# A change to a kernel

A Trainium2 kernel in raw Bass. Each change is traced through the code before it is run; then its result is given, and at the end why.

## The inputs

From the reference program:

~~~python
kernel_name = 'mk_cond_seq_d1_seqx_r4_90f3f4'
~~~

The reference program's inputs, by name, type and shape:

~~~text
x: float32 [8, 256, 256]
cond_1024: float32 [8, 256]
mask_BxS_bf1: bool [8, 256]
L0_cond_wq: float32 [256, 256]
L0_cond_bq: float32 [256]
L0_cond_wk: float32 [256, 256]
L0_cond_bk: float32 [256]
L0_cond_wv: float32 [256, 256]
L0_cond_bv: float32 [256]
L0_cond_wo: float32 [256, 256]
L0_cond_bo: float32 [256]
L0_cond_ln1_g: float32 [256]
L0_cond_ln1_b: float32 [256]
L0_cond_ada1_w: float32 [256, 512]
L0_cond_ada1_b: float32 [512]
L0_cond_ln2_g: float32 [256]
L0_cond_ln2_b: float32 [256]
L0_cond_ada2_w: float32 [256, 512]
L0_cond_ada2_b: float32 [512]
L0_cond_ff_w1: float32 [256, 1024]
L0_cond_ff_b1: float32 [1024]
L0_cond_ff_w2: float32 [1024, 256]
L0_cond_ff_b2: float32 [256]
~~~

## The kernel

This version passes the check below. Parts that the changes do not touch are left out, as marked.

~~~python
from contextlib import ExitStack
import concourse.bass as bass
from concourse import mybir
ALU = mybir.AluOpType
ACT = mybir.ActivationFunctionType
F32 = mybir.dt.float32
F32R = mybir.dt.float32r
U8 = mybir.dt.uint8
AX_X = mybir.AxisListType.X
P = 128
B, S, H, NH = 8, 256, 256, 16
HD = H // NH
ROT = HD // 2
FF = 4 * H
CC = H // P
TT = S // P
FC = FF // P
EPS = 1e-5
SCALE = float(HD) ** -0.5
MASKED = 1e30
G4 = 4
CHUNKS = 2 * NH // 2
SLOTS = 2 * NH // G4
HALF = NH // 2
ROW_MASK = 3 * HD
ROWS_A = ROW_MASK + 1
ROW_MAX = ROWS_A
ROWS_B = ROW_MAX + 2
W_QK, W_V = 0, CC * 2 * H
W_O = W_V + CC * H
W_1 = W_O + CC * H
W_2 = W_1 + CC * FF
W_ALL = W_2 + FC * H
W_CHUNK = 1024
VECS = {}
# ... lines 36 to 40 left out
N_VEC = _at
PARTS = ((0, 0), (1, 0), (0, 1))
def block_kernel(nc, x_d, condT_d, mask_row_d, mask_col_d, weights_d, ada_d, vecs_d, rope_d,
                 bo_d, bff2_d, ident_d, out_d):
    ctx = ExitStack()
    with ctx:
        def sb(name, shape, dt=F32):
            return ctx.enter_context(nc.sbuf_tensor(name, shape, dt))
        def ps(name, shape):
            return ctx.enter_context(nc.psum_tensor(name, shape, F32))
        def sem(name):
            return ctx.enter_context(nc.semaphore(name))
        x_sb = sb("x_sb", [P, B * TT, H])
# ... lines 54 to 57 left out
        ident = sb("ident", [P, P])
# ... lines 59 to 81 left out
        v_all = sb("v_all", [P, 4, TT, H])
# ... lines 83 to 89 left out
        xn = rows_n
# ... lines 91 to 94 left out
        ps_sc = ps("ps_sc", [P, 3, 2, S])
# ... lines 96 to 98 left out
        scratch = nc.dram_tensor("scratch", [2, 2, 2, 2, P, S], F32, kind="Internal").ap()
        mask_dram = nc.dram_tensor("mask_dram", [B, S], F32, kind="Internal").ap()
        BT = 4
        NBLK = B * TT // BT
        TB = BT * P
        h2s = qs[:, :, :, :].rearrange("p a h s -> p (a h s)").rearrange(
            "p (t l c n) -> p t l c n", t=NBLK, l=2, c=CC)
        mlp_room = ks[:, :, :, :].rearrange("p a h s -> p (a h s)")
        gs = mlp_room[:, 0:2 * 2 * TB].rearrange("p (f l n) -> p f l n", f=2, l=2)
        h2_32 = rcos[:, :, :].rearrange("p a s -> p (a s)").rearrange("p (c n) -> p c n", c=CC)
        g32 = rsin[:, :, :].rearrange("p a s -> p (a s)").rearrange("p (f n) -> p f n", f=2)
        y_sb = qk32[:, :, :]
        ps_t = ps_max
        ps_f = ps_sc[:, 0:2, :, :].rearrange("p f a s -> p f (a s)")
        ps_y = ps_m2[:, :, :].rearrange("p a (i c) -> p (a i) c", i=2)
        cond_in, x_in, small_in, ada_in = sem("cond_in"), sem("x_in"), sem("small_in"), sem("ada_in")
        w_in, w_hi, w_split = sem("w_in"), sem("w_hi"), sem("w_split")
        w_first_in, w_first_hi, w_first = sem("w_first_in"), sem("w_first_hi"), sem("w_first")
        stacks_set, v_ones_set, half_set = sem("stacks_set"), sem("v_ones_set"), sem("half_set")
        mask_ready, mask_out, mod_ready, mod_added, aff_half, aff_ready = (
            sem("mask_ready"), sem("mask_out"), sem("mod_ready"), sem("mod_added"), sem("aff_half"), sem("aff_ready"))
        norm_step, xn_ready, xn_turned, h_copied, h_hi, h_lo = (
            sem("norm_step"), sem("xn_ready"), sem("xn_turned"), sem("h_copied"), sem("h_hi"), sem("h_lo"))
        bo_added = sem("bo_added")
        qk_ready, qk_copied, v_ready, v_copied, v_ones_ready = (
            sem("qk_ready"), sem("qk_copied"), sem("v_ready"), sem("v_copied"), sem("v_ones_ready"))
        cos_done, sin_done, even_rotated, odd_rotated, qk_hi, qk_lo, qk_lo_odd = (
            sem("cos_done"), sem("sin_done"), sem("even_rotated"), sem("odd_rotated"), sem("qk_hi"), sem("qk_lo"),
            sem("qk_lo_odd"))
# ... lines 128 to 130 left out
        max_scores, max_taken, max_hi, max_lo, max_turned, max_copied = (
            sem("max_scores"), sem("max_taken"), sem("max_hi"), sem("max_lo"), sem("max_turned"), sem("max_copied"))
        scores_ready, exp_done, pv_done, o_copied, o_turned = (
            sem("scores_ready"), sem("exp_done"), sem("pv_done"), sem("o_copied"), sem("o_turned"))
        den_done, o_normed, on_turned, a_copied, a_hi, a_lo, attn_ready, attn_added = (
            sem("den_done"), sem("o_normed"), sem("on_turned"), sem("a_copied"), sem("a_hi"), sem("a_lo"),
            sem("attn_ready"), sem("attn_added"))
        var_ready, rstd_ready, n2_step, xn2_ready, xn2_turned, h2_copied, h2_hi, h2_lo, bff2_added = (
            sem("var_ready"), sem("rstd_ready"), sem("n2_step"), sem("xn2_ready"), sem("xn2_turned"), sem("h2_copied"), sem("h2_hi"), sem("h2_lo"),
            sem("bff2_added"))
        f_ready, g_done, g_hi, g_lo, ff2_done, y_added, out_written = (
            sem("f_ready"), sem("g_done"), sem("g_hi"), sem("g_lo"), sem("ff2_done"), sem("y_added"),
            sem("out_written"))
        def wait(eng, s, value):
            if not isinstance(value, int) or value > 0:
                eng.wait_ge(s, value)
        def lead(eng, *counts):
            for count in counts:
                if not isinstance(count, int):
                    eng.compute_val(count)
            eng.wait_ge(stacks_set, 1)
        def has(seq):
            return not isinstance(seq, int) or 0 <= seq < B
        def at(j, *which):
            return isinstance(j, int) and j in which
        def steps(eng, step):
            for j in range(-3, 1):
                step(j, j % 2)
            with eng.Fori(0, (B - 4) // 2) as i:
                step(2 * i + 1, 1)
                step(2 * i + 2, 0)
            for j in range(B - 3, B + 1):
                step(j, j % 2)
        def vec(name, k=0):
            col = VECS[name][0] + k
            return vecs[:, col:col + 1]
        EARLY = 100
        MISC = [
            (0, "max1", 0, max_copied, 2, 2),
            (1, "o1", -1, o_normed, 2, 2),
            (EARLY + 2, "xn", 3, h_copied, 1, 1),
            (2, "on", -1, a_copied, 1, 1),
            (EARLY + 4, "qk_even", 3, qk_copied, 2, 1),
            (4, "max0", 1, max_copied, 2, 1),
            (EARLY + 5, "qk_odd", 3, qk_copied, 2, 2),
            (5, "o0", 0, o_normed, 2, 1),
            (EARLY + 6, "proj_o", -1, attn_added, 1, 1),
            (EARLY + 7, "v", 3, v_copied, 1, 1),
        ]
        BANK = {name: n % 2 for n, (_, name, *_) in enumerate(MISC)}
        def wait_bank(pe, j, index):
# ... lines 182 to 193 left out
        def _(sp):
# ... lines 195 to 216 left out
            def load_max(par, turned, half):
                lead(sp, turned)
                sp.wait_ge(max_copied, turned)
                for l in range(2):
                    sp.dma_start(qs[ROW_MAX + l:ROW_MAX + l + 1, par, half * HALF:(half + 1) * HALF, :]
                                 .bitcast(F32),
                                 mT[l * HALF:(l + 1) * HALF, half, :].bitcast(F32)
                                 ).then_inc(maxrow_in[half], 16)
            def step(j, par):
                if has(j):
                    load_max(par, 2 * j + 2, 1)
                if has(j + 1):
                    if has(j - 1):
                        lead(sp, CHUNKS * j)
                        sp.wait_ge(scores_ready, CHUNKS * j)
                    else:
                        sp.wait_ge(stacks_set, 1)
                        sp.wait_ge(mask_out, 16)
                        sp.wait_ge(scratch_written, 16 * (j + 2))
                    load_stack(1 - par, mask_dram[bass.ds(j + 1, 1), :], 1)
                if has(j + 2):
                    lead(sp, j + 3)
                    sp.wait_ge(qk_lo_odd, j + 3)
                    sp.wait_ge(qk_lo, j + 3)
                    sp.wait_ge(qk_hi, j + 3)
                    if has(j):
                        lead(sp, 80 * (j + 1))
                        sp.wait_ge(stack_in[0], 80 * (j + 1))
                        sp.wait_ge(stack_in[1], 80 * (j + 1))
                    sp.dma_start(scratch[par].rearrange("k l e p s -> p (k l e) s"),
                                 parts[:, :, :, :, :].rearrange("p k l e s -> p (k l e) s").bitcast(F32)
                                 ).then_inc(scratch_written, 16)
                    lead(sp, 16 * (j + 3))
                    sp.wait_ge(scratch_written, 16 * (j + 3))
                    if has(j):
                        lead(sp, CHUNKS * j + CHUNKS // 2)
                        sp.wait_ge(scores_ready, CHUNKS * j + CHUNKS // 2)
                    else:
                        sp.wait_ge(stacks_set, 1)
                        sp.wait_ge(mask_out, 16)
                    load_stack(par, mask_dram[bass.ds(j + 2, 1), :], 0)
                if has(j + 1):
                    load_max(1 - par, 2 * j + 3, 0)
            steps(sp, step)
            for t in range(NBLK):
                sp.wait_ge(y_added, t + 1)
                sp.dma_start(out_d[2 * t:2 * t + 2].rearrange("b (t p) c -> p (b t) c", p=P),
                             y_sb).then_inc(out_written, 16)
            sp.wait_ge(out_written, 16 * NBLK)
        @block.gpsimd
        def _(pool):
            pool.memset(qs[0:64, :, :, :].bitcast(F32), 1.0)
            pool.memset(ks[0:64, :, :, :].bitcast(F32), -1.0).then_inc(stacks_set, 1)
            pool.memset(v_ones[:], 0.0).then_inc(v_ones_set, 1)
            pool.memset(minus_half[:], -0.5).then_inc(half_set, 1)
            def split_weights(n):
# ... lines 273 to 276 left out
                pool.tensor_tensor(wts[:, 1, cols], stage[:], wts[:, 0, cols].bitcast(F32),
                                   ALU.subtract).then_inc(w_split, 1)
            def inverse_deviation(n, count):
                pool.wait_ge(var_ready, count)
                pool.tensor_tensor(rstd[:, 0:n], var_eps[:, 0:n], minus_half[:, 0:n],
                                   ALU.pow).then_inc(rstd_ready, 1)
            def step(j, par):
                if has(j + 3):
                    if at(j, -3):
                        pool.wait_ge(half_set, 1)
                    else:
                        pool.wait_ge(xn_ready, j + 3)
                    inverse_deviation(TT, j + 4)
                if has(j + 2):
                    pool.wait_ge(qk_hi, j + 3)
                    pool.tensor_tensor(parts[:, :, 1, 1, :], rcos[:, 2:4, :],
                                       parts[:, :, 0, 1, :].bitcast(F32), ALU.subtract).then_inc(qk_lo_odd, 1)
                if has(j + 3):
                    pool.wait_ge(xn_ready, j + 4)
                    if at(j, -3):
                        pool.wait_ge(small_in, 16 * 7)
                    rows = x_sb[:, bass.ds((j + 3) * TT, TT), :]
                    pool.tensor_tensor(rows, rows, bo_bc[:].unsqueeze(1).to_broadcast([P, TT, H]),
                                       ALU.add).then_inc(bo_added, 1)
                if at(j, -3, -2, -1, 0):
                    split_weights(2 + j + 3)
                if has(j + 3):
                    pool.wait_ge(qk_copied, 2 * (j + 4))
                    wait(pool, even_rotated, j + 3)
                    pool.tensor_tensor(rsin[:], qk32[:],
                                       rope[:, 1:2, :].to_broadcast([P, 4, S]),
                                       ALU.mult).then_inc(sin_done, 1)
                    pool.wait_ge(sin_done, j + 4)
                    pool.wait_ge(cos_done, j + 4)
                    pool.tensor_tensor(rcos[:, 2:4, :], rcos[:, 2:4, :], rsin[:, 0:2, :],
                                       ALU.add).then_inc(odd_rotated, 1)
                if has(j + 1):
                    if at(j, -1):
                        pool.wait_ge(v_ones_set, 1)
                    pool.wait_ge(mask_ready, 2)
                    pool.wait_ge(v_copied, j + 2)
                    wait(pool, pv_done, SLOTS * j)
                    seq = v_all[:, bass.ds((j + 1) % 4, 1), :, :].rearrange("p a t c -> p (a t) c")
                    pool.tensor_copy(v_ones[:, 1 - par, :, :, 0:HD],
                                     seq.rearrange("p t (h d) -> p t h d", d=HD))
                    m = mask_col[:, bass.ds((j + 1) * TT, TT)]
                    pool.tensor_copy(v_ones[:, 1 - par, :, :, HD:HD + 1],
                                     m.unsqueeze(2).unsqueeze(3).to_broadcast([P, TT, NH, 1])
                                     ).then_inc(v_ones_ready, 1)
            steps(pool, step)
            for t in range(NBLK):
                inverse_deviation(BT, B + t + 1)
                pool.wait_ge(xn2_ready, t + 1)
                rows = x_sb[:, t * BT:(t + 1) * BT, :]
                pool.tensor_tensor(rows, rows, bff2_bc[:].unsqueeze(1).to_broadcast([P, BT, H]),
                                   ALU.add).then_inc(bff2_added, 1)
        @block.scalar
        def _(act):
            act.dma_start(x_sb[:, 0:TT, :], x_d[0].rearrange("(t p) c -> p t c", p=P)).then_inc(x_in, 16)
            act.dma_start(stage[:], weights_d[:, 0:W_CHUNK]).then_inc(w_first_in, 16)
            act.dma_start(qk32[:, :, :].rearrange("p a s -> p (a s)"),
                          weights_d[:, W_CHUNK:2 * W_CHUNK]).then_inc(w_first_in, 16)
            def copy_max(seq, half):
                act.wait_ge(max_turned, 2 * seq + half + 1)
                wait(act, maxrow_in[half], 32 * seq)
                act.activation(mT[:, half, :], ps_m2[0:2 * HALF, BANK[f"max{half}"], 0:S], ACT.Copy).then_inc(max_copied, 1)
            def load_weights(n):
                if n == 2:
                    act.wait_ge(w_first, 2)
                else:
                    act.wait_ge(w_split, n - 2)
                act.dma_start(stage[:], weights_d[:, n * W_CHUNK:(n + 1) * W_CHUNK]).then_inc(w_in, 16)
            def copy_out(seq, g):
                act.wait_ge(pv_done, SLOTS * seq + 2 * g + 2)
                wait(act, o_turned, 2 * seq + g // 2)
                act.activation(oT[:, g, :], ps_o[:, 0:S], ACT.Copy).then_inc(o_copied, 1)
            def step(j, par):
                if at(j, -3, -2, -1, 0):
                    load_weights(2 + j + 3)
                for s in range(SLOTS):
                    if has(j):
                        wait(act, pv_done, SLOTS * j + s - 1)
                        for c in (2 * s, 2 * s + 1):
                            act.wait_ge(scores_ready, CHUNKS * j + c + 1)
                            at_head = 2 * (c % 2)
                            act.activation(pT[:, s % 2, at_head:at_head + 2, :], ps_sc[:, c % 3, :, :],
                                           ACT.Exp, scale=SCALE).then_inc(exp_done, 1)
                    if s == 0 and has(j - 1):
                        copy_out(j - 1, 3)
                    if s in (2, 4, 6) and has(j):
                        copy_out(j, s // 2 - 1)
                    if s == 0 and has(j):
                        copy_max(j, 1)
                    if s == 1 and has(j + 2):
                        act.wait_ge(even_rotated, j + 3)
                        act.wait_ge(odd_rotated, j + 3)
                        wait(act, scratch_written, 16 * (j + 2))
                        act.activation(parts[:, :, 0, :, :].rearrange("p k e s -> p e k s"),
                                       rcos[:, :, :].rearrange("p (e k) s -> p e k s", e=2),
                                       ACT.Copy).then_inc(qk_hi, 1)
                    if s == 3 and has(j - 1):
                        act.wait_ge(on_turned, j + 1)
                        wait(act, a_lo, j)
                        for c in range(CC):
                            op = act.activation(aT32[:, c, :], ps_m2[:, BANK["on"], c * S:(c + 1) * S], ACT.Identity,
                                                bias=vec("bv", c))
                        op.then_inc(a_copied, 1)
                        act.wait_ge(a_copied, j)
                        wait(act, attn_ready, j)
                        act.activation(a_s[:, 0, :, :], aT32[:], ACT.Copy).then_inc(a_hi, 1)
                    if s == 2 and has(j + 3):
                        act.wait_ge(xn_turned, j + 4)
                        if at(j, -3):
                            act.wait_ge(aff_ready, 2)
# ... lines 391 to 403 left out
                    if s in (4, 5) and has(j + 3):
# ... lines 405 to 408 left out
                        for k in range(2):
                            op = act.activation(qk32[:, 2 * e + k, :], ps_m2[:, BANK[("qk_even", "qk_odd")[e]], k * S:(k + 1) * S],
                                                ACT.Identity, bias=vec("bqk", 2 * e + k))
                        op.then_inc(qk_copied, 1)
                    if s == 7 and has(j + 3):
                        act.wait_ge(v_ready, j + 4)
                        wait(act, v_ones_ready, j)
                        if at(j, -3):
                            act.wait_ge(mask_ready, 2)
                        for t in range(TT):
                            op = act.activation(
                                v_all[:, bass.ds((j + 3) % 4, 1), t, :].rearrange("p a c -> p (a c)"),
                                ps_m2[:, BANK["v"], t * H:(t + 1) * H], ACT.Copy,
                                scale=mask_col[:, bass.ds((j + 3) * TT + t, 1)])
                        op.then_inc(v_copied, 1)
            steps(act, step)
            def copy_norm2(t):
                act.wait_ge(xn2_turned, t + 1)
                wait(act, h2_lo, t)
                for c in range(CC):
                    for b in range(2):
                        op = act.activation(h2_32[:, c, b * S:(b + 1) * S],
                                            ps_t[:, c, b * S:(b + 1) * S], ACT.Identity,
                                            scale=aff[:, 1, 0, c, bass.ds(2 * t + b, 1)],
                                            bias=aff[:, 1, 1, c, bass.ds(2 * t + b, 1)])
                op.then_inc(h2_copied, 1)
            copy_norm2(0)
            for t in range(NBLK):
                for f in range(FC):
                    act.wait_ge(f_ready, t * FC + f + 1)
                    wait(act, g_lo, t * FC + f - 1)
                    act.activation(g32[:, f % 2, :], ps_f[:, f % 2, :], ACT.Gelu,
                                   bias=vec("ff_b1", f)).then_inc(g_done, 1)
                    if f == 4 and t + 1 < NBLK:
                        copy_norm2(t + 1)
        @block.vector
        def _(dve):
            dve.sem_inc(a_lo, 1)
            dve.wait_ge(small_in, 16 * 7)
            dve.tensor_copy(mask_col[:], mask_u8[:]).then_inc(mask_ready, 1)
            dve.tensor_scalar(mask_row[:], mrow_u8[:], -1.0, MASKED, ALU.add, ALU.mult).then_inc(mask_ready, 1)
            dve.wait_ge(w_first_in, 32)
            first = (stage[:], qk32[:, :, :].rearrange("p a s -> p (a s)"))
            for n in range(2):
                dve.tensor_copy(wts[:, 0, n * W_CHUNK:(n + 1) * W_CHUNK], first[n]).then_inc(w_first_hi, 1)
            for n in range(2):
                cols = slice(n * W_CHUNK, (n + 1) * W_CHUNK)
                dve.wait_ge(w_first_hi, n + 1)
                dve.tensor_tensor(wts[:, 1, cols], first[n], wts[:, 0, cols].bitcast(F32),
                                  ALU.subtract).then_inc(w_first, 1)
            for n in range(2):
                dve.wait_ge(mod_ready, 1)
# ... lines 461 to 467 left out
                for c in range(CC):
                    dve.tensor_scalar(aff[:, n, 0, c, :], ada_mod[:, n, CC + c, :], 1.0,
                                      vec(f"ln{n + 1}_g", c), ALU.add, ALU.mult)
                    dve.tensor_scalar(aff[:, n, 1, c, :], ada_mod[:, n, CC + c, :], 1.0,
                                      vec(f"ln{n + 1}_b", c), ALU.add, ALU.mult).then_inc(aff_half, 1)
                dve.wait_ge(aff_half, CC * (n + 1))
                dve.tensor_tensor(aff[:, n, 1, :, :], aff[:, n, 1, :, :], ada_mod[:, n, 0:CC, :],
                                  ALU.add).then_inc(aff_ready, 1)
            def norm_stats(seq_tile, n, step_sem, count, rstd_before):
                for t in range(n):
                    op = dve.bn_stats(stats[:, t, :], x_sb[:, bass.ds(seq_tile + t, 1), :].rearrange(
                        "p a c -> p (a c)"))
                op.then_inc(step_sem, 1)
                lead(dve)
                dve.wait_ge(step_sem, count + 1)
                for t in range(n):
                    op = dve.bn_aggr(mv[:, t, :], stats[:, t, :])
                op.then_inc(step_sem, 1)
                dve.wait_ge(step_sem, count + 2)
                wait(dve, rstd_ready, rstd_before)
                dve.tensor_scalar(var_eps[:, 0:n], mv[:, 0:n, 1:2].rearrange("p n a -> p (n a)"),
                                  EPS, None, ALU.add).then_inc(var_ready, 1)
            def norm_rows(seq_tile, n, rstd_count, ready):
                dve.wait_ge(rstd_ready, rstd_count)
                for t in range(n):
                    op = dve.tensor_scalar(xn[:, t, :], x_sb[:, bass.ds(seq_tile + t, 1), :].rearrange(
                        "p a c -> p (a c)"), mv[:, t, 0:1], rstd[:, t:t + 1], ALU.subtract, ALU.mult)
                op.then_inc(ready, 1)
            def split_max(seq, half):
                dve.wait_ge(max_taken, NH * seq + HALF * (half + 1))
                wait(dve, max_turned, 2 * (seq - 1) + half + 1)
                dve.tensor_copy(mparts[:, half, :, 0, :].bitcast(F32R), m32[:, half, :, :]).then_inc(max_hi, 1)
                dve.wait_ge(max_hi, 2 * seq + half + 1)
                dve.tensor_tensor(mparts[:, half, :, 1, :], m32[:, half, :, :], mparts[:, half, :, 0, :],
                                  ALU.subtract).then_inc(max_lo, 1)
            def normalise(seq, pair):
                bank = ps_m2[:, BANK[f"o{pair}"], :]
                dve.wait_ge(o_turned, 2 * seq + pair + 2)
                dve.reciprocal(rden[:], bank.rearrange("p (n d) -> p n d", d=2 * HD)[:, :, HD:HD + 1]
                               .rearrange("p n a -> p (n a)")).then_inc(den_done, 1)
                dve.wait_ge(den_done, 2 * seq + pair + 1)
                wait(dve, on_turned, seq + 1)
                num = bank.rearrange("p (g t j d) -> p g t j d", g=2, t=TT, j=G4)
                den = rden[:].rearrange("p (g t j) -> p g t j", g=2, t=TT)
                for t in range(TT):
                    op = dve.tensor_tensor(
                        o_n[:, t, pair * P:(pair + 1) * P].rearrange("p (g j d) -> p g j d", g=2, j=G4),
                        num[:, :, t, :, 0:HD],
                        den[:, :, t, :].unsqueeze(3).to_broadcast([P, 2, G4, HD]), ALU.mult)
                op.then_inc(o_normed, 1)
            def step(j, par):
                for s in range(SLOTS):
                    if has(j + 1):
                        for h in (2 * s, 2 * s + 1):
                            dve.wait_ge(max_scores, NH * (j + 1) + h + 1)
                            if h % HALF == 0:
                                wait(dve, max_lo, 2 * j + h // HALF + 1)
                            dve.tensor_reduce(
                                m32[:, h // HALF, :, h % HALF:h % HALF + 1].rearrange("p t a -> p (t a)"),
                                ps_max[:, h % 2, :].rearrange("p (t n) -> p t n", t=TT),
                                AX_X, ALU.max).then_inc(max_taken, 1)
                    if s == 0 and has(j + 3):
                        if isinstance(j, int) and j + 3 < 1:
                            dve.wait_ge(x_in, 16 * B)
                        norm_stats((j + 3) * TT, TT, norm_step, 2 * (j + 3), j + 3)
                    if s == 1 and has(j - 1):
                        normalise(j - 1, 1)
                    if s == 0 and has(j + 2):
                        dve.wait_ge(sin_done, j + 3)
                        dve.wait_ge(cos_done, j + 3)
                        dve.tensor_tensor(rcos[:, 0:2, :], rcos[:, 0:2, :], rsin[:, 2:4, :],
                                          ALU.subtract).then_inc(even_rotated, 1)
                    if s == 2 and has(j + 2):
                        dve.wait_ge(qk_hi, j + 3)
                        dve.wait_ge(even_rotated, j + 3)
                        dve.tensor_tensor(parts[:, :, 1, 0, :], rcos[:, 0:2, :],
                                          parts[:, :, 0, 0, :].bitcast(F32), ALU.subtract).then_inc(qk_lo, 1)
                    if s == 1 and has(j + 3):
                        wait(dve, xn_turned, j + 3)
                        norm_rows((j + 3) * TT, TT, j + 4, xn_ready)
                    if s == 3 and has(j + 3):
                        dve.wait_ge(h_hi, j + 4)
                        dve.tensor_tensor(hs[:, 1, :, :], h32, hs[:, 0, :, :].bitcast(F32),
                                          ALU.subtract).then_inc(h_lo, 1)
                    if s == 4 and has(j - 1):
                        dve.wait_ge(a_hi, j)
                        dve.tensor_tensor(a_s[:, 1, :, :], aT32[:], a_s[:, 0, :, :].bitcast(F32),
                                          ALU.subtract).then_inc(a_lo, 1)
                    if s == 3 and has(j + 1):
                        split_max(j + 1, 0)
                    if s == 6 and has(j - 1):
                        dve.wait_ge(attn_ready, j + 1)
                        dve.wait_ge(bo_added, j)
                        rows = x_sb[:, bass.ds((j - 1) * TT, TT), :]
                        dve.tensor_tensor(rows, ps_m2[:, BANK["proj_o"], :].rearrange("p (t c) -> p t c", t=TT), rows,
                                          ALU.add).then_inc(attn_added, 1)
                    if s == 5 and has(j):
                        normalise(j, 0)
                    if s == 6 and has(j + 3):
                        dve.wait_ge(qk_copied, 2 * (j + 4))
                        wait(dve, qk_lo, j + 3)
                        wait(dve, qk_lo_odd, j + 3)
                        dve.tensor_tensor(rcos[:], qk32[:], rope[:, 0:1, :].to_broadcast([P, 4, S]),
                                          ALU.mult).then_inc(cos_done, 1)
                    if s == 7 and has(j + 1):
                        split_max(j + 1, 1)
            steps(dve, step)
            def norm2(t):
                if t == 0:
                    dve.wait_ge(attn_added, B)
                    dve.wait_ge(xn_turned, B)
                else:
                    dve.wait_ge(xn2_turned, t)
                norm_stats(t * BT, BT, n2_step, 2 * t, B + t)
                norm_rows(t * BT, BT, B + t + 1, xn2_ready)
            def split_norm2(t):
                dve.wait_ge(h2_copied, t + 1)
                dve.tensor_copy(h2s[:, t, 0, :, :], h2_32).then_inc(h2_hi, 1)
                dve.wait_ge(h2_hi, t + 1)
                dve.tensor_tensor(h2s[:, t, 1, :, :], h2_32, h2s[:, t, 0, :, :].bitcast(F32),
                                  ALU.subtract).then_inc(h2_lo, 1)
            norm2(0)
            split_norm2(0)
            for t in range(NBLK):
                for f in range(FC):
                    dve.wait_ge(g_done, t * FC + f + 1)
                    wait(dve, ff2_done, t * FC + f - 1)
                    dve.tensor_copy(gs[:, f % 2, 0, :], g32[:, f % 2, :]).then_inc(g_hi, 1)
                    dve.wait_ge(g_hi, t * FC + f + 1)
                    dve.tensor_tensor(gs[:, f % 2, 1, :], g32[:, f % 2, :], gs[:, f % 2, 0, :].bitcast(F32),
                                      ALU.subtract).then_inc(g_lo, 1)
                    if f == 0 and t + 1 < NBLK:
                        norm2(t + 1)
                    if f == 5 and t + 1 < NBLK:
                        split_norm2(t + 1)
                dve.wait_ge(ff2_done, (t + 1) * FC)
                dve.wait_ge(bff2_added, t + 1)
                wait(dve, out_written, 16 * t)
                dve.tensor_tensor(y_sb, ps_y, x_sb[:, t * BT:(t + 1) * BT, :], ALU.add).then_inc(y_added, 1)
        @block.tensor
        def _(pe):
            for free in (o_turned, on_turned, attn_ready):
                pe.sem_inc(free, 1)
            pe.wait_ge(cond_in, 16)
            pe.wait_ge(ada_in, 16)
# ... lines 613 to 622 left out
            def w(l, col, n):
                return wts[:, l, col:col + n]
            def score_max(seq, par, h):
                if h % HALF == 0:
                    pe.wait_ge(stack_in[h // HALF], 80 * (seq + 1))
                wait(pe, max_taken, NH * seq + h - 1)
                for t in range(TT):
                    op = pe.matmul(ps_max[:, h % 2, t * S:(t + 1) * S],
                                   qs[0:ROWS_A, par, h, t * P:(t + 1) * P], ks[0:ROWS_A, par, h, :],
                                   start=True, stop=True)
                op.then_inc(max_scores, 1)
            def score_exp(seq, par, s):
                g, kt = s // 2, s % 2
                if s % (SLOTS // 2) == 0:
                    pe.wait_ge(maxrow_in[s // (SLOTS // 2)], 32 * (seq + 1))
                for c in (2 * s, 2 * s + 1):
                    wait(pe, exp_done, CHUNKS * seq + (c - 2 if c >= 3 else {0: 0, 1: -2, 2: -1}[c]))
                    for i in range(2):
                        h = g * G4 + 2 * (c % 2) + i
                        op = pe.matmul(ps_sc[:, c % 3, i, :], ks[0:ROWS_B, par, h, kt * P:(kt + 1) * P],
                                       qs[0:ROWS_B, par, h, :], start=True, stop=True)
                    op.then_inc(scores_ready, 1)
            def times_v(seq, par, s):
                g, kt = s // 2, s % 2
                if s == 0:
                    pe.wait_ge(v_ones_ready, seq + 1)
                pe.wait_ge(exp_done, CHUNKS * seq + 2 * s + 2)
                if kt == 0:
                    wait(pe, o_copied, NH // G4 * seq + g)
                for i in range(G4):
                    op = pe.matmul(ps_o[i * 32:(i + 1) * 32, 0:S], v_ones[:, par, kt, g * G4 + i, :],
                                   pT[:, s % 2, i, :], start=(kt == 0), stop=(kt == TT - 1))
                op.then_inc(pv_done, 1)
# ... lines 656 to 715 left out
            def step(j, par):
                def turns(place):
                    for index, (where, name, off, _, _, _) in enumerate(MISC):
                        if where == place and has(j + off):
                            wait_bank(pe, j, index)
                            misc(j, name)
                for s in range(SLOTS):
                    if has(j):
                        score_exp(j, par, s)
                    turns(EARLY + s)
                    if has(j + 1):
                        score_max(j + 1, 1 - par, 2 * s)
                        score_max(j + 1, 1 - par, 2 * s + 1)
                    if s == 0 and has(j - 1):
                        times_v(j - 1, 1 - par, SLOTS - 1)
                    if s > 0 and has(j):
                        times_v(j, par, s - 1)
                    turns(s)
            steps(pe, step)
            def turn_norm2(t):
                pe.wait_ge(xn2_ready, t + 1)
                wait(pe, h2_copied, t)
                for c in range(CC):
                    for i in range(BT):
                        op = pe.transpose(ps_t[:, c, i * P:(i + 1) * P], xn[:, i, c * P:(c + 1) * P], ident[:])
                op.then_inc(xn2_turned, 1)
            def ff1(t, f):
                if f == 0:
                    pe.wait_ge(h2_lo, t + 1)
                wait(pe, g_done, t * FC + f - 1)
                for n, (lw, la) in enumerate(PARTS):
                    for c in range(CC):
                        op = pe.matmul(ps_f[:, f % 2, :], w(lw, W_1 + c * FF + f * P, P), h2s[:, t, la, c, :],
                                       start=(n == 0 and c == 0), stop=(n == 2 and c == CC - 1))
                op.then_inc(f_ready, 1)
            def ff2(t, f):
                pe.wait_ge(g_lo, t * FC + f + 1)
                if f == 0:
                    wait(pe, y_added, t)
                for i in range(BT):
                    for n, (lw, la) in enumerate(PARTS):
                        op = pe.matmul(ps_y[:, i, :], gs[:, f % 2, la, i * P:(i + 1) * P],
                                       w(lw, W_2 + f * H, H), start=(f == 0 and n == 0 and i % 2 == 0),
                                       stop=(f == FC - 1 and n == 2), skip_group_check=True)
                op.then_inc(ff2_done, 1)
            pe.wait_ge(w_split, 4)
            turn_norm2(0)
            for t in range(NBLK):
                ff1(t, 0)
                ff1(t, 1)
                for f in range(FC):
                    ff2(t, f)
                    if f + 2 < FC:
                        ff1(t, f + 2)
                    if f == 2 and t + 1 < NBLK:
                        turn_norm2(t + 1)
def _chunks(a):
    c = a.shape[0] // P
    return a.reshape(c, P, -1).transpose(1, 0, 2).reshape(P, -1)
def kernel(**inputs):
    import numpy as np
    import concourse.bacc as bacc
    from concourse.bass_utils import run_bass_kernel_spmd
    a = {k.removeprefix("L0_cond_"): np.asarray(v) for k, v in inputs.items()}
    def rotary_columns(w, odd):
        return w.reshape(w.shape[0], NH, ROT, 2)[:, :, :, odd].transpose(0, 2, 1).reshape(w.shape[0], P)
# ... lines 782 to 804 left out
    args = [nc.dram_tensor(k, v.shape, mybir.dt.from_np(v.dtype), kind="ExternalInput").ap()
            for k, v in arrays.items()]
    out = nc.dram_tensor("out_dram", (B, S, H), F32, kind="ExternalOutput").ap()
# ... lines 808 to 811 left out
~~~

## The check

Each version is built for the chip and then run in the instruction-level simulator with its race detector on. The run must end, and the outputs must be finite and agree with the reference within bounds. A version can fail by a data race, a semaphore race, a deadlock, NaN or inf, wrong values, a read of memory that it has not written, or a refusal by the build. The simulator fills memory that was never written with NaN and refuses most reads of bytes that still belong to an earlier tile. The race detector takes semaphore waits and drains, with what follows from them, as order. Queue order serves between TensorE's matmuls and transposes, except in the row-tile case below; on another engine it does not order a compute instruction's write after an earlier compute instruction's read, whatever the distance. It also counts as data races, when nothing orders them, two engines on one PSUM bank and 32-partition quadrant, reads included; two matmuls from different row tiles of one tiling mode into one bank and quadrant; and two Pool instructions in which different Q7 cores both read or both write the same 16 partitions, the cores being counted from each operand's start partition. A wait on an engine's compute instruction covers its earlier compute instructions. Most reads of SBUF or PSUM bytes last written under another tensor's name are refused, padding included.

## Change 1, to the kernel above

~~~diff
--- before.py
+++ after.py
@@ -104,12 +104,14 @@
         h2s = qs[:, :, :, :].rearrange("p a h s -> p (a h s)").rearrange(
             "p (t l c n) -> p t l c n", t=NBLK, l=2, c=CC)
         mlp_room = ks[:, :, :, :].rearrange("p a h s -> p (a h s)")
-        gs = mlp_room[:, 0:2 * 2 * TB].rearrange("p (f l n) -> p f l n", f=2, l=2)
+        AHEAD = 4
+        gs = mlp_room[:, 0:AHEAD * 2 * TB].rearrange("p (f l n) -> p f l n", f=AHEAD, l=2)
         h2_32 = rcos[:, :, :].rearrange("p a s -> p (a s)").rearrange("p (c n) -> p c n", c=CC)
         g32 = rsin[:, :, :].rearrange("p a s -> p (a s)").rearrange("p (f n) -> p f n", f=2)
         y_sb = qk32[:, :, :]
         ps_t = ps_max
-        ps_f = ps_sc[:, 0:2, :, :].rearrange("p f a s -> p f (a s)")
+        ps_f = ps_sc[:, :, :, :].rearrange("p f a s -> p f (a s)")
+        xn2 = v_all[:, 0:BT // TT, :, :].rearrange("p a t c -> p (a t) c")
         ps_y = ps_m2[:, :, :].rearrange("p a (i c) -> p (a i) c", i=2)
         cond_in, x_in, small_in, ada_in = sem("cond_in"), sem("x_in"), sem("small_in"), sem("ada_in")
         w_in, w_hi, w_split = sem("w_in"), sem("w_hi"), sem("w_split")
@@ -138,8 +140,8 @@
         var_ready, rstd_ready, n2_step, xn2_ready, xn2_turned, h2_copied, h2_hi, h2_lo, bff2_added = (
             sem("var_ready"), sem("rstd_ready"), sem("n2_step"), sem("xn2_ready"), sem("xn2_turned"), sem("h2_copied"), sem("h2_hi"), sem("h2_lo"),
             sem("bff2_added"))
-        f_ready, g_done, g_hi, g_lo, ff2_done, y_added, out_written = (
-            sem("f_ready"), sem("g_done"), sem("g_hi"), sem("g_lo"), sem("ff2_done"), sem("y_added"),
+        f_ready, g_done, g_hi, g_lo, ff2_done, y_ready, y_added, out_written = (
+            sem("f_ready"), sem("g_done"), sem("g_hi"), sem("g_lo"), sem("ff2_done"), sem("y_ready"), sem("y_added"),
             sem("out_written"))
         def wait(eng, s, value):
             if not isinstance(value, int) or value > 0:
@@ -172,7 +174,7 @@
             (2, "on", -1, a_copied, 1, 1),
             (EARLY + 4, "qk_even", 3, qk_copied, 2, 1),
             (4, "max0", 1, max_copied, 2, 1),
-            (EARLY + 5, "qk_odd", 3, qk_copied, 2, 2),
+            (5, "qk_odd", 3, qk_copied, 2, 2),
             (5, "o0", 0, o_normed, 2, 1),
             (EARLY + 6, "proj_o", -1, attn_added, 1, 1),
             (EARLY + 7, "v", 3, v_copied, 1, 1),
@@ -259,10 +261,11 @@
                     load_max(1 - par, 2 * j + 3, 0)
             steps(sp, step)
             for t in range(NBLK):
-                sp.wait_ge(y_added, t + 1)
-                sp.dma_start(out_d[2 * t:2 * t + 2].rearrange("b (t p) c -> p (b t) c", p=P),
-                             y_sb).then_inc(out_written, 16)
-            sp.wait_ge(out_written, 16 * NBLK)
+                for b in range(2):
+                    sp.wait_ge(y_added, 2 * t + b + 1)
+                    sp.dma_start(out_d[2 * t + b].rearrange("(t p) c -> p t c", p=P),
+                                 y_sb[:, b * TT:(b + 1) * TT, :]).then_inc(out_written, 16)
+            sp.wait_ge(out_written, 16 * B)
         @block.gpsimd
         def _(pool):
             pool.memset(qs[0:64, :, :, :].bitcast(F32), 1.0)
@@ -325,11 +328,18 @@
                                      ).then_inc(v_ones_ready, 1)
             steps(pool, step)
             for t in range(NBLK):
+                wait(pool, xn2_ready, t)
                 inverse_deviation(BT, B + t + 1)
                 pool.wait_ge(xn2_ready, t + 1)
                 rows = x_sb[:, t * BT:(t + 1) * BT, :]
                 pool.tensor_tensor(rows, rows, bff2_bc[:].unsqueeze(1).to_broadcast([P, BT, H]),
                                    ALU.add).then_inc(bff2_added, 1)
+                pool.wait_ge(h2_copied, t + 1)
+                pool.wait_ge(scores_ready, CHUNKS * (B if t >= NBLK // 2 else B - 1))
+                pool.tensor_copy(h2s[:, t, 0, :, :], h2_32).then_inc(h2_hi, 1)
+                pool.wait_ge(h2_hi, t + 1)
+                pool.tensor_tensor(h2s[:, t, 1, :, :], h2_32, h2s[:, t, 0, :, :].bitcast(F32),
+                                   ALU.subtract).then_inc(h2_lo, 1)
         @block.scalar
         def _(act):
             act.dma_start(x_sb[:, 0:TT, :], x_d[0].rearrange("(t p) c -> p t c", p=P)).then_inc(x_in, 16)
@@ -367,7 +377,7 @@
                         copy_out(j, s // 2 - 1)
                     if s == 0 and has(j):
                         copy_max(j, 1)
-                    if s == 1 and has(j + 2):
+                    if s == 0 and has(j + 2):
                         act.wait_ge(even_rotated, j + 3)
                         act.wait_ge(odd_rotated, j + 3)
                         wait(act, scratch_written, 16 * (j + 2))
@@ -421,10 +431,15 @@
                                 ps_m2[:, BANK["v"], t * H:(t + 1) * H], ACT.Copy,
                                 scale=mask_col[:, bass.ds((j + 3) * TT + t, 1)])
                         op.then_inc(v_copied, 1)
-            steps(act, step)
+                    if s == 5 and at(j, B - 1):
+                        copy_norm2(0)
             def copy_norm2(t):
                 act.wait_ge(xn2_turned, t + 1)
-                wait(act, h2_lo, t)
+                if t == 0:
+                    act.wait_ge(qk_lo, B)
+                    act.wait_ge(qk_lo_odd, B)
+                else:
+                    act.wait_ge(h2_lo, t)
                 for c in range(CC):
                     for b in range(2):
                         op = act.activation(h2_32[:, c, b * S:(b + 1) * S],
@@ -432,15 +447,20 @@
                                             scale=aff[:, 1, 0, c, bass.ds(2 * t + b, 1)],
                                             bias=aff[:, 1, 1, c, bass.ds(2 * t + b, 1)])
                 op.then_inc(h2_copied, 1)
-            copy_norm2(0)
-            for t in range(NBLK):
-                for f in range(FC):
-                    act.wait_ge(f_ready, t * FC + f + 1)
-                    wait(act, g_lo, t * FC + f - 1)
-                    act.activation(g32[:, f % 2, :], ps_f[:, f % 2, :], ACT.Gelu,
-                                   bias=vec("ff_b1", f)).then_inc(g_done, 1)
-                    if f == 4 and t + 1 < NBLK:
-                        copy_norm2(t + 1)
+            def gelu(n):
+                f = n % FC
+                act.wait_ge(f_ready, n + 1)
+                wait(act, g_lo, n - 1)
+                act.activation(g32[:, n % 2, :], ps_f[:, n % 3, :], ACT.Gelu,
+                               bias=vec("ff_b1", f)).then_inc(g_done, 1)
+                wait(act, ff2_done, n - AHEAD + 1)
+                act.activation(gs[:, n % AHEAD, 0, :], ps_f[:, n % 3, :], ACT.Gelu,
+                               bias=vec("ff_b1", f)).then_inc(g_hi, 1)
+            steps(act, step)
+            for n in range(NBLK * FC):
+                gelu(n)
+                if n % FC == 4 and n // FC + 1 < NBLK:
+                    copy_norm2(n // FC + 1)
         @block.vector
         def _(dve):
             dve.sem_inc(a_lo, 1)
@@ -487,10 +507,10 @@
                 wait(dve, rstd_ready, rstd_before)
                 dve.tensor_scalar(var_eps[:, 0:n], mv[:, 0:n, 1:2].rearrange("p n a -> p (n a)"),
                                   EPS, None, ALU.add).then_inc(var_ready, 1)
-            def norm_rows(seq_tile, n, rstd_count, ready):
+            def norm_rows(rows, seq_tile, n, rstd_count, ready):
                 dve.wait_ge(rstd_ready, rstd_count)
                 for t in range(n):
-                    op = dve.tensor_scalar(xn[:, t, :], x_sb[:, bass.ds(seq_tile + t, 1), :].rearrange(
+                    op = dve.tensor_scalar(rows[:, t, :], x_sb[:, bass.ds(seq_tile + t, 1), :].rearrange(
                         "p a c -> p (a c)"), mv[:, t, 0:1], rstd[:, t:t + 1], ALU.subtract, ALU.mult)
                 op.then_inc(ready, 1)
             def split_max(seq, half):
@@ -516,6 +536,10 @@
                         den[:, :, t, :].unsqueeze(3).to_broadcast([P, 2, G4, HD]), ALU.mult)
                 op.then_inc(o_normed, 1)
             def step(j, par):
+                if has(j + 3):
+                    if isinstance(j, int) and j + 3 < 1:
+                        dve.wait_ge(x_in, 16 * B)
+                    norm_stats((j + 3) * TT, TT, norm_step, 2 * (j + 3), j + 3)
                 for s in range(SLOTS):
                     if has(j + 1):
                         for h in (2 * s, 2 * s + 1):
@@ -527,9 +551,13 @@
                                 ps_max[:, h % 2, :].rearrange("p (t n) -> p t n", t=TT),
                                 AX_X, ALU.max).then_inc(max_taken, 1)
                     if s == 0 and has(j + 3):
-                        if isinstance(j, int) and j + 3 < 1:
-                            dve.wait_ge(x_in, 16 * B)
-                        norm_stats((j + 3) * TT, TT, norm_step, 2 * (j + 3), j + 3)
+                        wait(dve, xn_turned, j + 3)
+                        norm_rows(xn, (j + 3) * TT, TT, j + 4, xn_ready)
+                    if s == 1 and at(j, B - 1):
+                        norm_stats(0, BT, n2_step, 0, B)
+                    if s == 2 and at(j, B - 1):
+                        dve.wait_ge(v_ones_ready, B)
+                        norm_rows(xn2, 0, BT, B + 1, xn2_ready)
                     if s == 1 and has(j - 1):
                         normalise(j - 1, 1)
                     if s == 0 and has(j + 2):
@@ -537,14 +565,11 @@
                         dve.wait_ge(cos_done, j + 3)
                         dve.tensor_tensor(rcos[:, 0:2, :], rcos[:, 0:2, :], rsin[:, 2:4, :],
                                           ALU.subtract).then_inc(even_rotated, 1)
-                    if s == 2 and has(j + 2):
+                    if s == 1 and has(j + 2):
                         dve.wait_ge(qk_hi, j + 3)
                         dve.wait_ge(even_rotated, j + 3)
                         dve.tensor_tensor(parts[:, :, 1, 0, :], rcos[:, 0:2, :],
                                           parts[:, :, 0, 0, :].bitcast(F32), ALU.subtract).then_inc(qk_lo, 1)
-                    if s == 1 and has(j + 3):
-                        wait(dve, xn_turned, j + 3)
-                        norm_rows((j + 3) * TT, TT, j + 4, xn_ready)
                     if s == 3 and has(j + 3):
                         dve.wait_ge(h_hi, j + 4)
                         dve.tensor_tensor(hs[:, 1, :, :], h32, hs[:, 0, :, :].bitcast(F32),
@@ -572,38 +597,34 @@
                     if s == 7 and has(j + 1):
                         split_max(j + 1, 1)
             steps(dve, step)
-            def norm2(t):
-                if t == 0:
-                    dve.wait_ge(attn_added, B)
-                    dve.wait_ge(xn_turned, B)
-                else:
-                    dve.wait_ge(xn2_turned, t)
-                norm_stats(t * BT, BT, n2_step, 2 * t, B + t)
-                norm_rows(t * BT, BT, B + t + 1, xn2_ready)
-            def split_norm2(t):
-                dve.wait_ge(h2_copied, t + 1)
-                dve.tensor_copy(h2s[:, t, 0, :, :], h2_32).then_inc(h2_hi, 1)
-                dve.wait_ge(h2_hi, t + 1)
-                dve.tensor_tensor(h2s[:, t, 1, :, :], h2_32, h2s[:, t, 0, :, :].bitcast(F32),
-                                  ALU.subtract).then_inc(h2_lo, 1)
-            norm2(0)
-            split_norm2(0)
-            for t in range(NBLK):
-                for f in range(FC):
-                    dve.wait_ge(g_done, t * FC + f + 1)
-                    wait(dve, ff2_done, t * FC + f - 1)
-                    dve.tensor_copy(gs[:, f % 2, 0, :], g32[:, f % 2, :]).then_inc(g_hi, 1)
-                    dve.wait_ge(g_hi, t * FC + f + 1)
-                    dve.tensor_tensor(gs[:, f % 2, 1, :], g32[:, f % 2, :], gs[:, f % 2, 0, :].bitcast(F32),
-                                      ALU.subtract).then_inc(g_lo, 1)
-                    if f == 0 and t + 1 < NBLK:
-                        norm2(t + 1)
-                    if f == 5 and t + 1 < NBLK:
-                        split_norm2(t + 1)
-                dve.wait_ge(ff2_done, (t + 1) * FC)
-                dve.wait_ge(bff2_added, t + 1)
-                wait(dve, out_written, 16 * t)
-                dve.tensor_tensor(y_sb, ps_y, x_sb[:, t * BT:(t + 1) * BT, :], ALU.add).then_inc(y_added, 1)
+            def add_residual(t):
+                for b in range(2):
+                    if b == 0:
+                        dve.wait_ge(y_ready, t + 1)
+                    else:
+                        dve.wait_ge(ff2_done, (t + 1) * FC)
+                    dve.wait_ge(bff2_added, t + 1)
+                    wait(dve, out_written, 16 * (2 * t + b - 1))
+                    dve.tensor_tensor(y_sb[:, b * TT:(b + 1) * TT, :], ps_y[:, b * TT:(b + 1) * TT, :],
+                                      x_sb[:, t * BT + b * TT:t * BT + (b + 1) * TT, :],
+                                      ALU.add).then_inc(y_added, 1)
+            for n in range(NBLK * FC):
+                t, f = n // FC, n % FC
+                dve.wait_ge(g_done, n + 1)
+                dve.wait_ge(g_hi, n + 1)
+                dve.tensor_tensor(gs[:, n % AHEAD, 1, :], g32[:, n % 2, :],
+                                  gs[:, n % AHEAD, 0, :].bitcast(F32), ALU.subtract).then_inc(g_lo, 1)
+                if f == 3 and t > 0:
+                    add_residual(t - 1)
+                if t + 1 < NBLK:
+                    if f == 0:
+                        if t == 0:
+                            dve.wait_ge(attn_added, 4)
+                        norm_stats((t + 1) * BT, BT, n2_step, 2 * (t + 1), B + t + 1)
+                    if f == 1:
+                        dve.wait_ge(xn2_turned, t + 1)
+                        norm_rows(xn2, (t + 1) * BT, BT, B + t + 2, xn2_ready)
+            add_residual(NBLK - 1)
         @block.tensor
         def _(pe):
             for free in (o_turned, on_turned, attn_ready):
@@ -723,6 +744,10 @@
                     if has(j):
                         score_exp(j, par, s)
                     turns(EARLY + s)
+                    if s == 4 and at(j, B - 1):
+                        turn_norm2(0)
+                    if at(j, B) and s in (1, 2, 4, 5):
+                        ff1({1: 0, 2: 1, 4: 2, 5: 3}[s])
                     if has(j + 1):
                         score_max(j + 1, 1 - par, 2 * s)
                         score_max(j + 1, 1 - par, 2 * s + 1)
@@ -731,44 +756,54 @@
                     if s > 0 and has(j):
                         times_v(j, par, s - 1)
                     turns(s)
-            steps(pe, step)
             def turn_norm2(t):
                 pe.wait_ge(xn2_ready, t + 1)
-                wait(pe, h2_copied, t)
+                if t == 0:
+                    pe.wait_ge(max_taken, NH * B)
+                else:
+                    pe.wait_ge(h2_copied, t)
                 for c in range(CC):
                     for i in range(BT):
-                        op = pe.transpose(ps_t[:, c, i * P:(i + 1) * P], xn[:, i, c * P:(c + 1) * P], ident[:])
+                        op = pe.transpose(ps_t[:, c, i * P:(i + 1) * P], xn2[:, i, c * P:(c + 1) * P], ident[:])
                 op.then_inc(xn2_turned, 1)
-            def ff1(t, f):
+            def ff1(n):
+                t, f = n // FC, n % FC
                 if f == 0:
                     pe.wait_ge(h2_lo, t + 1)
-                wait(pe, g_done, t * FC + f - 1)
-                for n, (lw, la) in enumerate(PARTS):
+                if n == 0:
+                    pe.wait_ge(w_split, 4)
+                if n < 3:
+                    pe.wait_ge(exp_done, CHUNKS * B)
+                else:
+                    pe.wait_ge(g_hi, n - 2)
+                for k, (lw, la) in enumerate(PARTS):
                     for c in range(CC):
-                        op = pe.matmul(ps_f[:, f % 2, :], w(lw, W_1 + c * FF + f * P, P), h2s[:, t, la, c, :],
-                                       start=(n == 0 and c == 0), stop=(n == 2 and c == CC - 1))
+                        op = pe.matmul(ps_f[:, n % 3, :], w(lw, W_1 + c * FF + f * P, P), h2s[:, t, la, c, :],
+                                       start=(k == 0 and c == 0), stop=(k == 2 and c == CC - 1))
                 op.then_inc(f_ready, 1)
-            def ff2(t, f):
-                pe.wait_ge(g_lo, t * FC + f + 1)
-                if f == 0:
-                    wait(pe, y_added, t)
+            def ff2(n):
+                t, f = n // FC, n % FC
+                pe.wait_ge(g_lo, n + 1)
                 for i in range(BT):
-                    for n, (lw, la) in enumerate(PARTS):
-                        op = pe.matmul(ps_y[:, i, :], gs[:, f % 2, la, i * P:(i + 1) * P],
-                                       w(lw, W_2 + f * H, H), start=(f == 0 and n == 0 and i % 2 == 0),
-                                       stop=(f == FC - 1 and n == 2), skip_group_check=True)
+                    if f == 0 and i % 2 == 0:
+                        if t == 0:
+                            pe.wait_ge(attn_added, B)
+                        else:
+                            pe.wait_ge(y_added, 2 * (t - 1) + i // 2 + 1)
+                    for k, (lw, la) in enumerate(PARTS):
+                        op = pe.matmul(ps_y[:, i, :], gs[:, n % AHEAD, la, i * P:(i + 1) * P],
+                                       w(lw, W_2 + f * H, H), start=(f == 0 and k == 0 and i % 2 == 0),
+                                       stop=(f == FC - 1 and k == 2), skip_group_check=True)
+                    if f == FC - 1 and i == 1:
+                        op.then_inc(y_ready, 1)
                 op.then_inc(ff2_done, 1)
-            pe.wait_ge(w_split, 4)
-            turn_norm2(0)
-            for t in range(NBLK):
-                ff1(t, 0)
-                ff1(t, 1)
-                for f in range(FC):
-                    ff2(t, f)
-                    if f + 2 < FC:
-                        ff1(t, f + 2)
-                    if f == 2 and t + 1 < NBLK:
-                        turn_norm2(t + 1)
+            steps(pe, step)
+            for n in range(NBLK * FC):
+                ff2(n)
+                if n + AHEAD < NBLK * FC:
+                    ff1(n + AHEAD)
+                if n % FC == 2 and n // FC + 1 < NBLK:
+                    turn_norm2(n // FC + 1)
 def _chunks(a):
     c = a.shape[0] // P
     return a.reshape(c, P, -1).transpose(1, 0, 2).reshape(P, -1)
~~~

### Trace

1. Hunks in order. `gs` grows to AHEAD = 4 slots of `ks`, `ps_f` to three banks of `ps_sc`, and `xn2` is a view of `v_all` slots 0 and 1. `y_ready` is a new semaphore. `qk_odd` moves from EARLY + 5 to place 5. SP writes the output as two DMAs per block, all on `out_written`. Pool takes the `h2s` split. Act moves the `qk_hi` copy to s = 0, takes `copy_norm2(0)` into step B-1, and runs gelu twice (to `g32` and `gs`). DVE moves norm_stats to the head of a step and norm_rows to s = 0, starts block 0's norm in step 7, and splits the residual into halves. PE takes `turn_norm2(0)` into step 7 and ff1(0..3) into step 8, with ff2 and ff1 four apart.

2. Room. `ks` is viewed as 2·16·256 = 8192 elements per partition; `gs` takes 4·2·512 = 4096, exactly parity 0. The last sequence of parity 0 is 6. The first `gs` write waits `f_ready` 1, and ff1(0) sits behind every score matmul on PE, so those reads are covered. `h2s` takes 2048 elements per t: t = 0, 1 in parity 0 of `qs`, t = 2, 3 in parity 1. Pool waits `CHUNKS * (B - 1)` for the first pair and `CHUNKS * B` for the second, which covers the last score reads of sequences 6 and 7. Closed.

3. `xn2`: who still reads `v_all`? Only Pool, into `v_ones`; `dve.wait_ge(v_ones_ready, B)` covers sequence 7 and all earlier ones. PE transposes `xn2` after `xn2_ready`. Its target `ps_max` was last read by the max reduces, and `pe.wait_ge(max_taken, NH * B)` covers them. Later blocks wait `h2_copied, t`. Closed.

4. `copy_norm2(0)` writes `rcos`. Act's own `qk_hi` read, DVE's `qk_lo` and Pool's `qk_lo_odd` are its last readers; the waits on `qk_lo` and `qk_lo_odd` at B cover them all, since `qk_lo` waits `qk_hi`. The function is defined before `steps(act, step)` is called. Closed.

5. Could the moves in the main loop deadlock? At step j, DVE runs norm_stats, the reduces for heads 0 and 1, norm_rows (Pool's `rstd_ready` j+4, at the head of Pool's step), then `even_rotated`. Act at s = 0 then takes `qk_hi`, after `copy_max(j, 1)`, which PE serves in turns(0). PE reaches turns(0) without `qk_hi` of this step: its scores use stacks loaded in step j-1. DVE's `qk_lo` at s = 1 waits on that act copy. No cycle. `mv` is rewritten at step j+1's head; DVE's `h_hi` wait at s = 3 covers norm_rows through `xn_turned`.

6. `qk_odd` at place 5 still precedes o0 in the list, so issue order and BANK are unchanged. It sits after times_v(j, 4), which needs exps 0..9, available from act's s = 4. Act's s = 5 copy follows its exps, and proj_o at EARLY + 6 comes later. `wait_bank` is partly left out, but the list order it goes by is the same.

7. Step 7: DVE at s = 1, 2 forms block 0; Pool has no more work in its steps after j = 6 and serves `rstd_ready` 9. PE at s = 4 transposes, act at s = 5 copies. Step 8: ff1(0..2) wait `exp_done` 128, which act finishes in step 7. ff1(3) at s = 5 waits `g_hi` 1; act's last work in step 8 is the "on" copy at s = 3, served by PE's turns(2), so gelu(0) follows and PE moves on. No cycle.

8. MLP. `ps_f` bank n % 3: ff1(n) waits `g_hi` n-2, so gelu(n-3) has read it twice. `g32` slot: gelu(n) waits `g_lo` n-1. `gs` slot: gelu waits `ff2_done` n-3. For n = 11: ff1(11) follows ff2(7), and `ff2_done` 8 is met. PE's ff2(8) waits `y_added` 1, which DVE produces after n = 11 in add_residual(0). That needs only gelu(11), already fed. For ff1(8), `h2_lo` 2 needs act's copy after gelu(4), fed by ff1(4) after ff2(0). No cycle.

9. `ps_y`: halves b = 0, 1 are banks 0 and 1 of `ps_m2`. ff2(0) waits `attn_added` 8, which lies behind the last o1, on and proj_o readers. `y_ready` comes on i = 1's last matmul, when PE turns to bank 1; DVE reads bank 0. The next group waits `y_added` 2(t-1)+1 or +2 per bank. Closed. norm_stats of block 1 reads sequences 2 and 3 after `attn_added` 4; Pool's bias add waits `xn2_ready`.

10. Output. SP runs `sp.wait_ge(y_added, 2 * t + b + 1)` and issues a DMA `.then_inc(out_written, 16)`, without waiting for the earlier DMA. DVE runs `wait(dve, out_written, 16 * (2 * t + b - 1))`. Values: (0,0) gives -16 and (0,1) gives 0, both skipped; (1,0) gives 16; (1,1) gives 32; (2,0) gives 48.

11. Is only one output DMA outstanding at DVE's wait for 16? With both early waits skipped, `y_added` 1 and 2 come without any DMA having finished. SP issues DMA 0 and DMA 1 back to back, both on `out_written`. The wait for 16 means DMA 0, which reads `y_sb` half 0, the half DVE is about to rewrite. But DMA 1's increments count toward the same 16. Nothing orders DMA 1 after DVE's wait or after DMA 0's end.

12. Could the shared SP queue order the two? The Trainium skill's DMA page says completion is not FIFO per issuing engine and that two DMAs in flight on one semaphore can fill each other's count; it asks for one semaphore per in-flight slot. So the wait can be met by different increments. The same holds at 32, where DMA 2 may be in flight beside DMA 1. Before the change, one DMA per block and a wait for 16·t before the next `y_added` left only one in flight.

13. Do other shared counts excuse it? `maxrow_in` takes two DMAs but is waited at 32 per pair; `x_in` and `w_first_in` are waited at their totals. SP's final 16·8 is a total too. Only DVE's partial waits on `out_written` stand open.

14. Weighing: the early MLP start, bank rotation and slot reuse all close by named waits. The one fault is the partial wait on `out_written` with two DMAs outstanding, present in every build of this program. Its consequence, a rewrite of `y_sb` half 0 under a running DMA, follows from the ambiguous wait. The forecast is a semaphore race at DVE's wait for 16 in add_residual(1). The remaining doubt is whether the checker treats one queue's DMAs as finishing in order.

Verdict before the run: it fails with a semaphore race (chance of passing: 20 in 100).

### Result

The version failed with a semaphore race.

~~~text
SemaphoreRace: DVE (I-2390) waits for semaphore $178 out_written >= 16, which can be met by SP (I-318) (incremented it to 16) and also by SP (I-320) (incremented it to 32): on hardware the wait may pass after either.
~~~

## Trying a fix

Step 11 found this fault: DVE's wait for `out_written` >= 16 in `add_residual(1)` can be met by SP's I-318 or I-320, the two halves of block 0. A repair needs one semaphore per `y_sb` half; half `b` then waits for `16 * t`.

~~~diff
--- before.py
+++ after.py
@@ -143,5 +143,5 @@
         f_ready, g_done, g_hi, g_lo, ff2_done, y_ready, y_added, out_written = (
             sem("f_ready"), sem("g_done"), sem("g_hi"), sem("g_lo"), sem("ff2_done"), sem("y_ready"), sem("y_added"),
-            sem("out_written"))
+            [sem("out_written_0"), sem("out_written_1")])
         def wait(eng, s, value):
             if not isinstance(value, int) or value > 0:
@@ -265,6 +265,7 @@
                     sp.wait_ge(y_added, 2 * t + b + 1)
                     sp.dma_start(out_d[2 * t + b].rearrange("(t p) c -> p t c", p=P),
-                                 y_sb[:, b * TT:(b + 1) * TT, :]).then_inc(out_written, 16)
-            sp.wait_ge(out_written, 16 * B)
+                                 y_sb[:, b * TT:(b + 1) * TT, :]).then_inc(out_written[b], 16)
+            for b in range(2):
+                sp.wait_ge(out_written[b], 16 * NBLK)
         @block.gpsimd
         def _(pool):
@@ -605,5 +606,5 @@
                         dve.wait_ge(ff2_done, (t + 1) * FC)
                     dve.wait_ge(bff2_added, t + 1)
-                    wait(dve, out_written, 16 * (2 * t + b - 1))
+                    wait(dve, out_written[b], 16 * t)
                     dve.tensor_tensor(y_sb[:, b * TT:(b + 1) * TT, :], ps_y[:, b * TT:(b + 1) * TT, :],
                                       x_sb[:, t * BT + b * TT:t * BT + (b + 1) * TT, :],
~~~

Each semaphore now has one DMA in flight: block t's DMA of half b follows `y_added` 2t + b + 1, which DVE gives only after `out_written[b]` reached 16t. SP ends on 64 for each, four DMAs of 16. One more semaphore is used, and the waits add no cycle, since DVE's wait for `out_written[b]` to reach 16t needs only DMAs of earlier blocks, whose `y_added` DVE has already given. The remaining risk is a second fault in the early MLP start or the moved main-loop pieces, hidden by the first message. Chance of passing: 77 in 100.

The patched version passed the check.

The pass confirms that one semaphore per half closes the fault, and that no second fault hid behind it for this check. It does not prove each moved hunk alone, and the patched version was not run on a chip. The patch cures the fault at the price of one more semaphore: SP may still have both halves in flight, and DVE still waits only for the half that it rewrites. No other printed wait needs the same mending. The try's "A repair needs one semaphore per `y_sb` half" is too strong: SP could instead keep one semaphore and wait for each output DMA to finish before it issues the next, at the price of having only one half in flight.

## Why change 1 failed

The rule is on the Trainium skill's DMA page: a DMA's engines finish independently, so with two DMAs in flight on one semaphore, 16 increments do not show that one given DMA has ended. Within one ring DMA 1's increment follows DMA 0's read, but nothing orders the engines. A chip is exposed too: one engine can count twice while another still reads half 0. Before the change, `wait(dve, out_written, 16 * t)` left one DMA outstanding.

The trace in hindsight. Steps 10 to 12 decided it, with the right cause and values.

Step 5 is false in "its scores use stacks loaded in step j-1": `load_stack(par, mask_dram[bass.ds(j + 2, 1), :], 0)` loads half 0 of a sequence two steps ahead, and half 1 of the max rows comes from `load_max(par, 2 * j + 2, 1)` in step j itself.

Step 7 is false in "act's last work in step 8 is the "on" copy": the `a_hi` activation follows it at s = 3, after a wait for `attn_ready` 8. The pass of the patched version shows that neither slip hid a fault for this check.

Step 5's `h_hi` argument and step 6's `wait_bank` rested on left-out lines. The result settles step 14's doubt: one queue does not make the DMAs finish in order for the checker.

To carry over. When one DMA per buffer is split into several that share a completion semaphore, check each partial wait for a later DMA that may already be in flight. If there is one, wait for the total of the DMAs that may be in flight, give each separately reused part its own semaphore, or order the later DMA after the wait or after the completion of the DMAs that the wait counts.
